# A change to a kernel

A Trainium2 kernel in Tile. Each change is traced through the code before it is run; then its result is given, and at the end why.

## The inputs

From the reference program:

~~~python
kernel_name = 'mk_decoder_preln_d1_seqx_r4_9d57a5'
~~~

The reference program's inputs, by name, type and shape:

~~~text
x: float32 [8, 256, 1024]
ctx_4096: float32 [8, 256, 1024]
L0_attn_Win: float32 [128, 1024]
L0_attn_bin: float32 [128]
L0_attn_ln1_w: float32 [4, 128]
L0_attn_ln1_b: float32 [4, 128]
L0_attn_phz_re: float32 [4, 128]
L0_attn_phz_im: float32 [4, 128]
L0_attn_lc_re: float32 [4, 128]
L0_attn_lc_im: float32 [4, 128]
L0_attn_sc_lin: float32 [4, 128]
L0_attn_ln2_w: float32 [4, 128]
L0_attn_ln2_b: float32 [4, 128]
L0_attn_W1: float32 [4, 512, 128]
L0_attn_b1: float32 [4, 512]
L0_attn_W2: float32 [4, 128, 512]
L0_attn_b2: float32 [4, 128]
L0_attn_lnl_w: float32 [128]
L0_attn_lnl_b: float32 [128]
L0_attn_Wout: float32 [1024, 128]
L0_attn_bout: float32 [1024]
L0_xattn_conv_w: float32 [1, 2, 7]
L0_xattn_bn_gamma: float32 [1]
L0_xattn_bn_beta: float32 [1]
L0_ffn_gate_w: float32 [1024, 8]
L0_ffn_expert_w: float32 [8, 1024, 1024]
~~~

## The kernel

This version passes the check below. Parts that the changes do not touch are left out, as marked.

~~~python
import contextlib
import itertools
from contextlib import ExitStack
import concourse.bass as bass
import concourse.tile as tile
from concourse import mybir
from concourse.masks import make_identity
from concourse._compat import with_exitstack
F32 = mybir.dt.float32
U8 = mybir.dt.uint8
I32 = mybir.dt.int32
AF = mybir.ActivationFunctionType
ALU = mybir.AluOpType
AX = mybir.AxisListType
P = 128
B, S, D = 8, 256, 1024
NT = B * S // P
DEPTH, DIM, DFF = 4, 128, 512
NK = D // P
NCH = 4
CT = 512
E = 8
EPS = 1e-5
TOPC = 154
DROP = S - TOPC
TILES = 4
EARLY = 2
HEADS = 2
MORE = B * S // P - TILES
HELD = 5
LISTED = 26
ALWAYS = 4
BRANCHES = 8
FAR = 1 << 20
SENT = -3.4028234663852886e38
TINY = 1e-30
TAPS = 7
PARTS = 4
GH = B * NK // PARTS
TRIALS = 5
SHARE = -0.2563
REACH = 0.6
SLOPE = 84.0
_COLS = {}
# ... lines 45 to 53 left out
NVEC = _at
@with_exitstack
def decoder_kernel(ctx: ExitStack, tc: tile.TileContext, x_t, x_rows, ctx_t, vecs, win_t, w1_t, w2_t, wout_t,
                   bout, gate_w, expert_w, out):
    nc = tc.nc
    const = ctx.enter_context(tc.tile_pool(name="const", bufs=1))
    until_routed = ctx.enter_context(ExitStack())
    xpool = ctx.enter_context(tc.tile_pool(name="x", bufs=1, side="right"))
    maskp = until_routed.enter_context(tc.tile_pool(name="mask", bufs=1, side="right"))
    statp = until_routed.enter_context(tc.tile_pool(name="stats", bufs=1, side="right"))
    w1p = until_routed.enter_context(tc.tile_pool(name="w1", bufs=1, side="right"))
    until_gates = ctx.enter_context(ExitStack())
    psum = until_gates.enter_context(tc.tile_pool(name="psum", bufs=2, space=bass.MemoryType.PSUM))
    tp_bufs, mm_bufs, st_bufs = 2, 3, 2
    def ps_tp():
        return psum.tile([P, CT], F32, tag="tp", name="ps_tp", bufs=tp_bufs)
    def ps_mm():
        return psum.tile([P, CT], F32, tag="mm", name="ps_mm", bufs=mm_bufs)
    def ps_st():
        return psum.tile([P, CT], F32, tag="st", name="ps_st", bufs=st_bufs)
    psum_cols = until_gates.enter_context(tc.tile_pool(name="psum_cols", bufs=1, space=bass.MemoryType.PSUM))
    shared = psum_cols.tile([P, 16, 32], F32, name="ps_cols")
    places = itertools.cycle(range(16))
    def ps_cols():
        return shared[:, next(places), :]
    ident = const.tile([P, P], F32, name="ident")
    make_identity(nc, ident)
    ones = const.tile([P, P], F32, name="ones")
    nc.gpsimd.memset(ones, 1.0)
    mean_x = const.tile([P, P], F32, name="mean_x")
    nc.gpsimd.memset(mean_x, 1.0 / D)
    mean_w = const.tile([P, 1], F32, name="mean_w")
    nc.gpsimd.memset(mean_w, 1.0 / DIM)
    root = const.tile([P, NT // NCH], F32, name="minus_half")
    nc.gpsimd.memset(root, -0.5)
    center = const.tile([P, P], F32, name="center")
    nc.vector.tensor_scalar(center, ident, 1.0 / DIM, None, ALU.subtract)
    eps_t = const.tile([P, 1], F32, name="eps_t")
    nc.gpsimd.memset(eps_t, EPS)
    upper = const.tile([P, P], F32, name="upper")
# ... lines 94 to 96 left out
    def numbered(name, pattern, n, base=0, step=1, pool=const):
        i = pool.tile([P, n], I32, name=f"{name}_i")
        nc.gpsimd.iota(i, pattern=pattern, base=base, channel_multiplier=step)
        f = pool.tile([P, n], F32, name=name)
        nc.gpsimd.tensor_copy(f, i)
        return f
    token = numbered("token", [[P, NT]], NT, base=P)
    ebase = numbered("ebase", [[TILES * P, E]], E, step=0)
    ejump = numbered("ejump", [[(MORE - TILES) * P, E]], E, base=(E - 1) * TILES * P, step=0)
    dram = ctx.enter_context(tc.tile_pool(name="dram", bufs=1, space=bass.MemoryType.DRAM))
    SLOTS = E * (TILES + MORE) * P
    meta = dram.tile([SLOTS + P, HELD], F32, name="meta")
    x2_rows = dram.tile([P + B * S, D], F32, name="x2_rows")
    vec = const.tile([P, NVEC], F32, name="vec")
    nc.scalar.dma_start(out=vec, in_=vecs)
    gw = const.tile([P, NK, E], F32, name="gw")
    nc.scalar.dma_start(out=gw, in_=gate_w)
    bo = const.tile([P, NK], F32, name="bo")
    nc.scalar.dma_start(out=bo, in_=bout)
    def col(name, i=0):
        at, n = _COLS[name]
        return vec[:, at + i : at + i + 1]
    def cols(name):
        at, n = _COLS[name]
        return vec[:, at : at + n]
    xs = [xpool.tile([P, NK, CT], F32, tag=f"x{c}", name=f"x{c}") for c in range(NCH)]
    mean_of = const.tile([P, NT], F32, name="mean_of")
    inv_std = const.tile([P, NT], F32, name="inv_std")
    def over_features(rs):
        rb = ps_st()
        for q in range(4):
            nc.tensor.transpose(rb[:, q * P : (q + 1) * P], rs[:, q : q + 1].to_broadcast([P, P]), ident)
        return rb
    def after(ins, others, reason):
        for o in others:
            tc.add_manual_dep(ins, o.name, mybir.DependencyInfo(
                mybir.DependencyClass.Sync, mybir.DependencyReason.DATA), reason=reason)
    with ExitStack() as early:
        tkp = early.enter_context(tc.tile_pool(name="topk", bufs=1))
        v = nc.vector
        fails = tkp.tile([P, PARTS], F32, name="fails", bufs=1)
        place = tkp.tile([P, 8], F32, name="place", bufs=1)
        for r in range(8):
            nc.gpsimd.memset(place[:, r : r + 1], float(r + 1))
        power = tkp.tile([P, GH], F32, name="power", bufs=1)
        nc.gpsimd.memset(power, 0.5)
        def signs(n):
            return float(S - 2 * n)
        def load_ctx(hb):
            ctx_h = tkp.tile([P, GH, S], F32, tag="ctx", name="ctx", bufs=2)
            for q in range(GH // 4):
                b, g = divmod(hb * (GH // 4) + q, 2)
                nc.sync.dma_start(out=ctx_h[:, 4 * q : 4 * q + 4, :].rearrange("p j c -> p (j c)"),
                                  in_=ctx_t[b, g])
            return ctx_h
        ctxs = []
        def search(hb):
            ctx_h = ctxs[hb] if hb < len(ctxs) else load_ctx(hb)
            def small(name, n=1, dt=F32):
                shape = [P, GH] if n == 1 else [P, GH, n]
                return tkp.tile(shape, dt, tag=f"tk_{name}", name=f"tk_{name}", bufs=2)
            def pair(name, dt=F32):
                return tkp.tile([P, 2, GH], dt, tag=f"tk_{name}", name=f"tk_{name}", bufs=2)
# ... lines 160 to 166 left out
            ends = tkp.tile([P, 2, 2, GH], F32, tag="tk_ends", name="tk_ends", bufs=2)
# ... lines 168 to 173 left out
            for n in range(TRIALS - 1):
                for i in range(GH):
                    junk = tkp.tile([P, S], F32, tag="tkj", name="tkj")
# ... lines 177 to 195 left out
            for i in range(GH):
                hid = tkp.tile([P, S], F32, tag="hid", name="hid")
# ... lines 198 to 203 left out
            oh, prod = small("oh", 8), small("prod", 8)
            v.tensor_tensor(oh, place.unsqueeze(1).to_broadcast([P, GH, 8]),
                            k.unsqueeze(2).to_broadcast([P, GH, 8]), ALU.is_equal)
            v.tensor_tensor(prod, oh, m8, ALU.mult)
# ... lines 208 to 223 left out
        waiting = [search(hb) for hb in range(PARTS)]
        going = []
        steps = 0
        def advance(n):
            nonlocal steps
            for _ in range(n):
                if waiting and (not going or (len(going) == 1 and steps >= 3)):
                    going.append(waiting.pop(0))
                while going:
                    one = going.pop(0)
                    if next(one, True) is None:
                        going.append(one)
                        break
                    if waiting:
                        going.append(waiting.pop(0))
                steps += 1
        smax = statp.tile([P, 2, B, NK], F32, name="smax")
        ssum = statp.tile([P, 2, B, NK], F32, name="ssum")
        def kept_and_dropped(c):
            for u in range(2):
                b = 2 * c + u
                for k in range(NK):
                    src = xs[c][:, k, u * S : (u + 1) * S]
                    comb = statp.tile([P, 2, S], F32, tag="comb", name="comb", bufs=3)
                    for st, (x0, x1, op) in enumerate(((src, mask[:, b, k, :], ALU.mult),
                                                       (src, comb[:, 0, :], ALU.subtract))):
                        nc.vector.tensor_tensor_reduce(comb[:, st, :], x0, x1, 1.0, SENT, op, ALU.max,
                                                       accum_out=smax[:, st, b, k : k + 1])
                    for st in range(2):
                        nc.scalar.activation(comb[:, st, :], comb[:, st, :], AF.Copy,
                                             accum_out=ssum[:, st, b, k : k + 1])
        def normed_x1(c):
            rb = over_features(inv_std[:, 4 * c : 4 * c + 4])
            for g in range(2):
                o = slice(4 * g, 4 * g + 4)
                nc.vector.tensor_tensor(xs[c][:, o, :], xs[c][:, o, :],
                                        rb.unsqueeze(1).to_broadcast([P, 4, CT]), ALU.mult)
        with ExitStack() as dec:
            wp = dec.enter_context(tc.tile_pool(name="wdec", bufs=1))
            w1 = w1p.tile([P, DEPTH, DFF], F32, name="w1")
            band = w1[:, 0:2, 0 : 3 * P]
            def band_tap(ch, k):
                if k == 0:
                    nc.gpsimd.memset(band[:, ch], 0.0)
                o = P + TAPS // 2 - k
                nc.vector.scalar_tensor_tensor(band[:, ch, o : o + P], ident, col("conv_w", ch * TAPS + k),
                                               band[:, ch, o : o + P], ALU.mult, ALU.add)
            w2 = wp.tile([P, DEPTH, DFF // P, DIM], F32, name="w2")
            win = wp.tile([P, NK, DIM], F32, tag="w_io", name="win")
            b1 = wp.tile([P, DEPTH * 4], F32, name="b1f")
            b2 = wp.tile([P, DEPTH], F32, name="b2f")
            turned_w = wp.tile([P, DEPTH, DIM], F32, name="turned_w")
            h = [wp.tile([P, CT], F32, tag=f"h{c}", name=f"h{c}") for c in range(NCH)]
            turn = wp.tile([P, DEPTH, 2, S], F32, name="turn")
            decay = wp.tile([P, DEPTH], F32, name="decay")
            init_a = wp.tile([P, DEPTH], F32, name="init_a")
            init_b = wp.tile([P, DEPTH], F32, name="init_b")
            lp = dec.enter_context(tc.tile_pool(name="lay", bufs=2))
            def line_tile(name):
                return lp.tile([P, CT], F32, tag="y", name=name, bufs=4)
            def columns_std(cols, out_):
                ve = lp.tile([P, 4], F32, tag="ve", name="ve", bufs=4)
                nc.vector.tensor_scalar(ve, cols[:, 0:4], EPS, None, ALU.add)
                nc.gpsimd.tensor_tensor(out_, ve, root, ALU.pow)
            def wide_inverse_std(src, out_):
                vr = ps_mm()
                for g in range(NK // 2):
                    sq = lp.tile([P, 2, CT], F32, tag="sq", name="sq")
                    nc.scalar.activation(sq, src[:, 2 * g : 2 * g + 2, :], AF.Square)
                    for k in range(2):
                        nc.tensor.matmul(out=vr, lhsT=mean_x, rhs=sq[:, k, :], start=(2 * g + k == 0),
                                         stop=(2 * g + k == NK - 1))
                line = line_tile("line")[0:1, :]
                nc.scalar.copy(line, vr[0:1, :])
                st = ps_cols()
                for q in range(4):
                    nc.tensor.transpose(st[:, q : q + 1], line[:, q * P : (q + 1) * P], ident[0:1, 0:1])
                columns_std(st, out_)
            nc.sync.dma_start(out=win, in_=win_t)
            def load_x(c):
                for g in range(2):
                    o = slice(4 * g, 4 * g + 4)
                    nc.sync.dma_start(out=xs[c][:, o, :], in_=x_t[c, :, o, :])
            rows = []
            def load_rows(c):
                r = maskp.tile([P, CT // P, D], F32, tag="mask", name="rows")
                nc.sync.dma_start(out=r, in_=x_rows[c])
                mv = lp.tile([P, 4, 2], F32, tag="mv", name="mv")
                for q in range(4):
                    st = lp.tile([P, 2, 6], F32, tag="bn", name="bn", bufs=2)
                    for g in range(2):
                        nc.vector.bn_stats(st[:, g, :], r[:, q, g * CT : (g + 1) * CT])
                    nc.vector.bn_aggr(mv[:, q, :], st)
                nc.vector.tensor_copy(mean_of[:, 4 * c : 4 * c + 4], mv[:, :, 0])
                ve = lp.tile([P, 4], F32, tag="ve", name="ve", bufs=4)
                nc.vector.tensor_scalar(ve, mv[:, :, 1], EPS, None, ALU.add)
                rs = lp.tile([P, 4], F32, tag="rs0", name="rs0", bufs=4)
                nc.gpsimd.tensor_tensor(rs, ve, root, ALU.pow)
                rows.append(rs)
            load_rows(0)
            load_x(0)
            ctxs.append(load_ctx(0))
            nc.sync.dma_start(out=w1, in_=w1_t)
            nc.sync.dma_start(out=w2, in_=w2_t)
# ... lines 328 to 330 left out
            load_x(2)
            ctxs.append(load_ctx(1))
            load_rows(3)
            load_x(3)
            zero = tkp.tile([P, S], F32, tag="hid", name="zero")
# ... lines 336 to 339 left out
            mask = maskp.tile([P, B, NK, S], U8, tag="mask", name="mask")
            v = nc.vector
            def small(name):
                return wp.tile([P, DEPTH], F32, tag=f"tab_{name}", name=name)
            powers = []
            def phases(some):
# ... lines 346 to 349 left out
                for m, (pc, ps) in enumerate(powers):
                    n = 1 << m
                    lo, hi = slice(0, n), slice(n, 2 * n)
                    tmp = lp.tile([P, 2, 2, S], F32, tag="mi", name="tab_tmp")
# ... lines 354 to 369 left out
            with tc.high_priority():
# ... lines 371 to 399 left out
                pc, ps = ur, ui
                powers.append((pc, ps))
                for n in range(1, S.bit_length() - 1):
                    c2, s2, q0 = small(f"pc{n}"), small(f"ps{n}"), small(f"pq{n}")
# ... lines 404 to 408 left out
                    pc, ps = c2, s2
                    powers.append((pc, ps))
                phases(slice(0, 1))
                mod = small("mod")
# ... lines 413 to 427 left out
            off = wp.tile([P, NK], F32, name="off")
# ... lines 429 to 435 left out
            omm = lp.tile([P, CT], F32, tag="z", name="omm")
# ... lines 437 to 440 left out
            bin_c = wp.tile([P, 1], F32, name="bin_c")
            v.tensor_copy(bin_c, bp[:, 0:1])
            def start(c):
                hps = ps_tp()
                for k in range(NK):
                    nc.tensor.matmul(out=hps, lhsT=win[:, k, :], rhs=xs[c][:, k, :],
                                     start=(k == 0), stop=(k == NK - 1))
                rb = over_features(rows[c])
                rbs = lp.tile([P, CT], F32, tag="z", name="rbs")
                nc.scalar.copy(rbs, rb)
                v.tensor_tensor(h[c], hps, rbs, ALU.mult)
                nc.scalar.activation(h[c], h[c], AF.Identity, bias=bin_c)
            start(0)
            advance(2)
            t16 = wp.tile([P, 16], F32, name="t16")
# ... lines 456 to 472 left out
            def inverse_std(src):
                sq = line_tile("sq1")
                nc.scalar.activation(sq, src, AF.Square)
                st = ps_cols()
                for q in range(4):
                    nc.tensor.matmul(out=st[:, q : q + 1], lhsT=sq[:, q * P : (q + 1) * P], rhs=mean_w,
                                     start=True, stop=True)
                rs = lp.tile([P, 4], F32, tag="rs", name="rs", bufs=4)
                columns_std(st, rs)
                return over_features(rs)
            def both(v, dims):
                return v.unsqueeze(dims).to_broadcast([P, 2, 2, S])
            def recurrence(l, c):
# ... lines 486 to 490 left out
                mi = lp.tile([P, 2, 2, S], F32, tag="mi", name="mi", bufs=2)
                nc.vector.tensor_tensor(mi, both(s, 1), both(turn[:, l], 2), ALU.mult)
                for a, ini in enumerate((init_a, init_b)):
                    for q in range(2):
                        nc.vector.tensor_tensor_scan(
# ... lines 496 to 499 left out
            def second_norm(l, c, mi):
# ... lines 501 to 509 left out
                z = lp.tile([P, CT], F32, tag="z", name="z")
                nc.vector.tensor_tensor(z, xc, rbs, ALU.mult)
                return xc, z
            def feedforward(l, c, xc, z):
                fs = []
                for f in range(DFF // P):
# ... lines 516 to 518 left out
                    ft = lp.tile([P, CT], F32, tag="f", name="f", bufs=4)
                    nc.scalar.activation(ft, fps, AF.Silu, bias=b1[:, 4 * l + f : 4 * l + f + 1])
                    fs.append(ft)
                for f, ft in enumerate(fs):
                    nc.tensor.matmul(out=xc, lhsT=w2[:, l, f, :], rhs=ft, start=False,
                                     stop=(f == DFF // P - 1), skip_group_check=True)
                nc.scalar.activation(h[c], xc, AF.Identity, bias=b2[:, l : l + 1])
            def put_out(c):
                at_c = slice(4 * c, 4 * c + 4)
                rb = inverse_std(h[c])
                z = lp.tile([P, CT], F32, tag="z", name="z")
                nc.vector.tensor_tensor(z, h[c], rb, ALU.mult)
                mq = ps_cols()
                for q in range(4):
                    nc.tensor.matmul(out=mq[:, q : q + 1], lhsT=z[:, q * P : (q + 1) * P], rhs=wo_mean,
                                     start=True, stop=True)
                mb = over_features(mean_of[:, at_c])
                zm = line_tile("zm")
                v.tensor_tensor(zm, z, mb, ALU.add)
                v.scalar_tensor_tensor(mean_of[:, at_c], mq[:, 0:4], bo_mean, mean_of[:, at_c], ALU.add,
                                       ALU.add)
                for k in range(NK):
                    op = ps_tp()
                    nc.tensor.matmul(out=op, lhsT=wo[:, k, :], rhs=zm, start=True, stop=True)
                    v.scalar_tensor_tensor(xs[c][:, k, :], op, bo[:, k : k + 1], xs[c][:, k, :], ALU.add,
                                           ALU.add)
                wide_inverse_std(xs[c], inv_std[:, at_c])
            def weights_out():
                wo = wp.tile([P, NK, DIM], F32, tag="w_io", name="wo")
# ... lines 548 to 553 left out
                wo_mean = wp.tile([P, 1], F32, name="wo_mean")
# ... lines 555 to 560 left out
                bo_mean = wp.tile([P, 1], F32, name="bo_mean")
                v.tensor_reduce(bo_mean, bp[:, 0:NK], AX.X, ALU.add)
                v.tensor_scalar(bo, bo, bo_mean, None, ALU.subtract)
                for g in range(2):
# ... lines 565 to 568 left out
                    off = lp.tile([P, CT], F32, tag="z", name="off")
# ... lines 570 to 572 left out
                return wo, wo_mean, bo_mean
            cells = [(l, c) for l in range(DEPTH) for c in range(NCH)]
            last = len(cells) - NCH
            scanned, summed = {}, {}
            for n in range(len(cells) + 4):
                if n < len(cells):
                    scanned[n] = recurrence(*cells[n])
                if n == 0:
                    phases(slice(1, DEPTH))
                if n + 1 < NCH:
                    start(n + 1)
                if n == NCH:
                    wo, wo_mean, bo_mean = weights_out()
                if 0 <= n - 1 < len(cells):
# ... lines 587 to 593 left out
                for ch in range(2):
                    for k in range(TAPS):
                        if n == (ch + 1) * NCH + 2 + k // 2:
                            band_tap(ch, k)
                if last <= n - 4:
                    kept_and_dropped(cells[n - 4][1])
        advance(PARTS * (TRIALS + 3))
        bad = tkp.tile([P, 1], F32, name="bad", bufs=1)
# ... lines 602 to 604 left out
        any_ = tkp.tile([1, 1], I32, name="any", bufs=1)
        v.tensor_copy(any_, bp[0:1, 0:1])
        wrong = nc.values_load(any_[0:1, 0:1], min_val=0, max_val=P)
    with tc.If(wrong != 0):
        with tc.tile_pool(name="slow", bufs=2) as tkp:
            for b in range(B):
                for g in range(2):
                    raw = tkp.tile([P, 4, S], F32, tag="raw", name="raw", bufs=1)
                    nc.sync.dma_start(out=raw.rearrange("p j c -> p (j c)"), in_=ctx_t[b, g])
                    t = tkp.tile([P, 4, S], F32, tag="tk", name="tk")
                    nc.scalar.mul(t, raw[:, :, ::-1], -1.0)
                    for j in range(4):
                        w = t[:, j, :]
                        left = DROP
                        while left > 0:
                            m8 = tkp.tile([P, 8], F32, tag="m8", name="m8", bufs=4)
# ... lines 621 to 625 left out
                    nc.vector.tensor_scalar(mask[:, b, 4 * g : 4 * g + 4, :], t[:, :, ::-1], SENT,
                                            None, ALU.is_gt)
        for c in range(NCH):
            kept_and_dropped(c)
    ep = ctx.enter_context(tc.tile_pool(name="route", bufs=2))
    heads = ep.tile([P, HEADS * EARLY], I32, name="heads", bufs=1)
    nc.gpsimd.iota(heads, pattern=[[TILES * P, HEADS], [P, EARLY]], base=0, channel_multiplier=1)
    ROWS = SLOTS // P + 1
    vacant_i = ep.tile([P, ROWS], I32, name="vacant_i", bufs=1)
    nc.gpsimd.iota(vacant_i, pattern=[[1, ROWS]], base=0, channel_multiplier=1)
    vacant = ep.tile([P, ROWS, HELD], F32, name="vacant", bufs=1)
    nc.gpsimd.memset(vacant, 0.0)
    nc.gpsimd.tensor_copy(vacant[:, :, 0], vacant_i)
    past = ep.tile([P, ROWS], F32, name="past", bufs=1)
    for least in (2 * P, P):
        nc.gpsimd.tensor_scalar(past, vacant[:, :, 0], float(least), -float(P), ALU.is_ge, ALU.mult)
        nc.gpsimd.tensor_tensor(vacant[:, :, 0], vacant[:, :, 0], past, ALU.add)
    empty = [nc.scalar.dma_start(out=meta.rearrange("(p r) w -> p r w", p=P), in_=vacant).ins]
    mp = ps_st()
    for k in range(NK):
        nc.tensor.matmul(out=mp[:, 0:E], lhsT=mean_x, rhs=gw[:, k, :], start=(k == 0), stop=(k == NK - 1))
    gwm = ep.tile([P, E], F32, name="gwm", bufs=1)
    nc.vector.tensor_copy(gwm, mp[:, 0:E])
    gwc = ep.tile([P, NK, E], F32, name="gwc", bufs=1)
    nc.vector.tensor_tensor(gwc, gw, gwm.unsqueeze(1).to_broadcast([P, NK, E]), ALU.subtract)
    std = ep.tile([P, NT], F32, name="std", bufs=1)
    nc.vector.reciprocal(std, inv_std)
    sp_ = ctx.enter_context(tc.tile_pool(name="slots", bufs=2))
    with tc.tile_pool(name="xattn", bufs=2) as cp:
        NC = B * NK
        for st, n in ((0, TOPC), (1, DROP)):
            nc.vector.tensor_scalar(ssum[:, st], ssum[:, st], 1.0 / S, S / n, ALU.mult, ALU.mult)
        z_ps = ps_tp()
        zv = z_ps[:, 0:P].rearrange("p (q j) -> p q j", j=NK)
        for ch, src in enumerate((smax, ssum)):
            lines = src.rearrange("p s b j -> p (s b) j")
            nc.tensor.matmul(out=zv, lhsT=band[:, ch, P : 2 * P], rhs=lines, start=(ch == 0), stop=False)
            nc.tensor.matmul(out=zv[:, :, 1:NK], lhsT=band[:, ch, 2 * P :], rhs=lines[:, :, 0 : NK - 1],
# ... lines 664 to 666 left out
        share = cp.tile([P, P], F32, name="share", bufs=1)
        nc.gpsimd.memset(share, 1.0 / (B * D))
        def by_stream(t):
            return t.rearrange("p (s r) -> p s r", s=2)
        def stream_mean(src):
            one = cp.tile([P, 2], F32, tag="one", name="one")
            nc.vector.tensor_reduce(one, by_stream(src), AX.X, ALU.add)
            mp = ps_st()
            nc.tensor.matmul(out=mp[:, 0:2], lhsT=share, rhs=one, start=True, stop=True)
            return mp[:, 0:2]
        got = cp.tile([P, 2], F32, name="got", bufs=1)
        nc.vector.tensor_copy(got, stream_mean(z_ps[:, 0:P]))
        z = cp.tile([P, P], F32, name="zc", bufs=1)
        nc.vector.tensor_tensor(by_stream(z), by_stream(z_ps[:, 0:P]), got.unsqueeze(2).to_broadcast([P, 2, NC]),
                                ALU.subtract)
        zq = cp.tile([P, P], F32, name="zq", bufs=1)
        nc.vector.tensor_tensor(zq, z, z, ALU.mult)
        sd = cp.tile([P, 2], F32, name="bn_sd", bufs=1)
        nc.scalar.activation(sd, stream_mean(zq), AF.Sqrt, bias=eps_t)
        rsd = cp.tile([P, 2], F32, name="bn_rs", bufs=1)
# ... lines 687 to 690 left out
        gT = cp.tile([P, 2, B, NK], F32, name="gT", bufs=1)
        nc.scalar.activation(gT.rearrange("p s b j -> p (s b j)"), z, AF.Sigmoid)
        gd = cp.tile([P, B, NK], F32, name="gd", bufs=1)
        nc.vector.tensor_tensor(gd, gT[:, 0], gT[:, 1], ALU.subtract)
        lg = ep.tile([P, NT, 2 * E], F32, name="lg", bufs=1)
        nc.gpsimd.memset(lg, SENT)
        pay = ep.tile([P, 2, NT, HELD], F32, name="pay", bufs=1)
        for m in range(2):
            nc.vector.tensor_copy(pay[:, m, :, 0], token)
            nc.vector.memset(pay[:, m, :, 4], float(1 - m))
        count = ep.tile([P, E], F32, name="count", bufs=1)
        TC = NT // NCH
        def grid(name, bufs=2):
            return ep.tile([P, TC, E], F32, tag=name, name=name, bufs=bufs)
        def over_experts(v):
            return v.unsqueeze(2).to_broadcast([P, TC, E])
        scatters = []
        paid = []
        written = [[] for c in range(NCH)]
        def route(c, before):
            at_c = slice(TC * c, TC * c + TC)
            mv = ep.tile([P, TC, 2], F32, tag="ts_mv", name="ts_mv")
            lrow = ps_st()
            for k in range(NK):
                nc.tensor.matmul(out=lrow[0:E, :], lhsT=gwc[:, k, :], rhs=xs[c][:, k, :], start=(k == 0),
                                 stop=(k == NK - 1))
            lline = ep.tile([E, CT], F32, tag="lline", name="lline")
            nc.scalar.copy(lline, lrow[0:E, :])
            lt = ps_st()
            for q in range(TC):
                o = slice(q * P, (q + 1) * P)
                nc.tensor.transpose(lt[:, q * E : (q + 1) * E], lline[:, o], ident[0:E, 0:E])
            nc.vector.tensor_copy(lg[:, at_c, 0:E], lt[:, 0 : TC * E].rearrange("p (q e) -> p q e", q=TC))
            m8 = ep.tile([P, TC, 8], F32, tag="top8", name="top8")
            left = ep.tile([P, TC, 2 * E], F32, tag="leftover", name="leftover")
            df, wt, sel = grid("df"), grid("wt"), grid("sel")
            for q in range(TC):
                nc.vector.max(m8[:, q, :], lg[:, TC * c + q, 0:E])
            nc.vector.tensor_tensor(df, lg[:, at_c, 0:E], m8[:, :, 0:1].to_broadcast([P, TC, E]),
                                    ALU.subtract)
            nc.vector.memset(m8[:, :, 2:8], SENT)
# ... lines 732 to 735 left out
            for q in range(TC):
                o = slice(q * E, (q + 1) * E)
                first = before is None
                nc.tensor.matmul(out=rank[:, o], lhsT=upper, rhs=sel[:, q, :], start=True, stop=first)
                if not first:
                    nc.tensor.matmul(out=rank[:, o], lhsT=ones, rhs=before, start=False, stop=True)
                upto = ep.tile([P, E], F32, tag="upto", name="upto", bufs=6)
                if first:
                    nc.vector.tensor_copy(upto, sel[:, q, :])
                else:
                    nc.vector.tensor_tensor(upto, before, sel[:, q, :], ALU.add)
                before = upto
            rank = rank[:, 0 : TC * E].rearrange("p (q e) -> p q e", q=TC)
            slot, key = grid("slot"), grid("key")
            by_e = ebase.unsqueeze(1).to_broadcast([P, TC, E])
            nc.vector.scalar_tensor_tensor(slot, rank, float(TILES * P),
                                           ejump.unsqueeze(1).to_broadcast([P, TC, E]), ALU.is_ge, ALU.mult)
            nc.vector.tensor_tensor(slot, slot, rank, ALU.add)
            nc.vector.tensor_tensor(slot, slot, by_e, ALU.add)
            nc.vector.tensor_scalar(key, sel, -float(FAR), float(FAR), ALU.mult, ALU.add)
            nc.vector.tensor_tensor(key, key, by_e, ALU.add)
            low = ep.tile([P, TC], F32, tag="low", name="low")
# ... lines 758 to 762 left out
            def of_both(m, which, what):
                prod = grid("prod")
                nc.vector.tensor_tensor(prod, which, what, ALU.mult)
                got = ep.tile([P, TC], F32, tag=f"got{m}", name=f"got{m}")
                nc.vector.tensor_reduce(got, prod, AX.X, ALU.add)
                return got
            for m, which in enumerate((isa, isb)):
                at = ep.tile([P, TC], I32, tag=f"at{m}", name=f"at{m}", bufs=NCH)
                nc.vector.tensor_copy(at, of_both(m, which, slot))
                places.append(at)
            for q in range(TC):
                i = TC * c + q
                o = slice(q * P, (q + 1) * P)
                row = ep.tile([P, D], F32, tag="row", name="row", bufs=6)
                st = ep.tile([P, 2, 6], F32, tag="ts_st", name="ts_st", bufs=4)
                for g in range(2):
                    pt = ps_tp()
                    for k in range(4):
                        nc.tensor.transpose(pt[:, k * P : (k + 1) * P], xs[c][:, 4 * g + k, o], ident)
                    nc.scalar.activation(row[:, g * CT : (g + 1) * CT], pt, AF.Identity,
                                         bias=mean_of[:, i : i + 1])
                    stats = nc.vector.bn_stats(st[:, g, :], row[:, g * CT : (g + 1) * CT]).ins
                    if c == NCH - 1:
                        after(stats, paid, "the closing tiles' payload goes first")
                nc.vector.bn_aggr(mv[:, q, :], st)
                written[c].append(nc.sync.dma_start(out=x2_rows[(i + 1) * P : (i + 2) * P, :], in_=row).ins)
            with tc.high_priority() if c == NCH - 2 else contextlib.nullcontext():
                rs = ep.tile([P, TC], F32, tag="ts_rs", name="ts_rs")
                nc.vector.tensor_scalar(rs, mv[:, :, 1], EPS, None, ALU.add)
                nc.gpsimd.tensor_tensor(rs, rs, root, ALU.pow)
                nm = ep.tile([P, TC], F32, tag="ts_nm", name="ts_nm")
                nc.vector.scalar_tensor_tensor(nm, mv[:, :, 0], -1.0, rs, ALU.mult, ALU.mult)
                for m, what in enumerate((rs, nm)):
                    nc.vector.tensor_copy(pay[:, :, at_c, 2 + m], what.unsqueeze(1).to_broadcast([P, 2, TC]))
                nc.vector.tensor_tensor(df, df, over_experts(rs), ALU.mult)
                nc.scalar.activation(df, df, AF.Exp)
                nc.vector.tensor_tensor(wt, sel, df, ALU.mult)
                tot = ep.tile([P, TC], F32, tag="tot", name="tot")
                nc.vector.tensor_reduce(tot, wt, AX.X, ALU.add)
                nc.vector.reciprocal(tot, tot)
                nc.vector.tensor_tensor(wt, wt, over_experts(tot), ALU.mult)
                for m, which in enumerate((isa, isb)):
                    paid[:] = [nc.vector.tensor_copy(pay[:, m, at_c, 1], of_both(2 + m, which, wt)).ins]
            for q in range(TC):
                for m, at in enumerate(places):
                    move = nc.gpsimd.indirect_dma_start(
                        out=meta, out_offset=bass.IndirectOffsetOnAxis(ap=at[:, q : q + 1], axis=0),
                        in_=pay[:, m, TC * c + q, :], in_offset=None, bounds_check=SLOTS - 1,
                        oob_is_err=False).ins
                    for other in scatters:
                        tc.declare_no_dep(move, other, reason="distinct slots")
                    after(move, empty, "vacant first")
                    scatters.append(move)
                    written[c].append(move)
            return before
        until_gates.close()
        tp_bufs, mm_bufs, st_bufs = 3, 2, 3
        psum = ctx.enter_context(tc.tile_pool(name="psum_rows", bufs=2, space=bass.MemoryType.PSUM))
        def gated(c):
            sb = over_features(std[:, TC * c : TC * c + TC])
            for u in range(2):
                b = 2 * c + u
                for g in range(2):
                    gate = cp.tile([P, 4, S], F32, tag="gate", name="gate", bufs=4)
# ... lines 827 to 834 left out
        before = None
        gated(0)
        for c in range(NCH):
            if c + 1 < NCH:
                gated(c + 1)
            before = route(c, before)
            total = ps_st()
            if c == NCH - 2:
                nc.tensor.matmul(out=total[:, 0:E], lhsT=ones, rhs=before, start=True, stop=True)
                spare = ep.tile([P, E], F32, name="spare", bufs=1)
                nc.vector.tensor_scalar(spare, total[:, 0:E], -1.0 / P, float(EARLY), ALU.mult, ALU.add)
                upto = ep.tile([P, E], F32, name="upto_spare", bufs=1)
                nc.vector.scalar_tensor_tensor(upto, spare, 0.0, before, ALU.max, ALU.add)
# ... lines 848 to 851 left out
    wpool = ctx.enter_context(tc.tile_pool(name="wnext", bufs=1))
    tb = ctx.enter_context(tc.tile_pool(name="list", bufs=1))
    holders = itertools.cycle([(xpool, ("x0", "x1")), (xpool, ("x2", "x3"))])
    def weight_tiles(holder=None):
        pool, tags = holder or next(holders)
        return [pool.tile([P, NK, CT], F32, tag=tag, name=f"w_{tag}") for tag in tags]
    def load_weights(e):
        ws = weight_tiles()
        for g, w in enumerate(ws):
            for kh in range(2):
                h = NK // 2
                nc.sync.dma_start(
                    out=w[:, kh * h : (kh + 1) * h, :],
                    in_=expert_w[e, kh * h * P : (kh + 1) * h * P, g * CT : (g + 1) * CT].rearrange(
                        "(k p) o -> p k o", p=P))
        return [[ws[g][:, k, :] for g in range(2)] for k in range(NK)]
    def gather_weights(rows, holder=None):
        ws = weight_tiles(holder)
        by_k = []
        for k in range(NK):
            w = ws[k // 4][:, 2 * (k % 4) : 2 * (k % 4) + 2, :]
            nc.gpsimd.indirect_dma_start(
                out=w.rearrange("p g o -> p (g o)"), out_offset=None,
                in_=expert_w.rearrange("e k o -> (e k) o"),
                in_offset=bass.IndirectOffsetOnAxis(ap=rows[:, k : k + 1], axis=0),
                bounds_check=E * D - 1)
            by_k.append([w[:, g, :] for g in range(2)])
        return by_k
    def not_after(ins, others):
        for o in others:
            tc.declare_no_dep(ins, o, reason="tokens and slots of other chunks")
    ROWS_THEN = P + (NCH - 1) * CT
    def gathered(token, tag="src", bufs=4, apart=(), into=None):
        src = sp_.tile([P, D], F32, tag=tag, name="src", bufs=bufs)
        read = nc.gpsimd.indirect_dma_start(
            out=src, out_offset=None, in_=x2_rows[0:ROWS_THEN, :] if apart else x2_rows,
            in_offset=bass.IndirectOffsetOnAxis(ap=token, axis=0),
            bounds_check=(ROWS_THEN if apart else P + B * S) - 1).ins
        not_after(read, apart)
        if into is not None:
            into.append(src)
            return read
        return src
    def apply(ws, src, token, held, apart=()):
        weight, scale, shift, first = held
        xn = sp_.tile([P, D], F32, tag="xn", name="xn", bufs=2)
        nc.scalar.activation(xn, src, AF.Identity, bias=shift, scale=scale)
        y = sp_.tile([P, D], F32, tag="y", name="y", bufs=3)
        nc.scalar.mul(y, src, first)
        xT = sp_.tile([P, D], F32, tag="xT", name="xT", bufs=2)
        for g in range(2):
            tp = ps_tp()
            for k in range(4):
                kk = 4 * g + k
                nc.tensor.transpose(tp[:, k * P : (k + 1) * P], xn[:, kk * P : (kk + 1) * P], ident)
            if g == 0:
                nc.scalar.copy(xT[:, 0:CT], tp)
            else:
                nc.vector.tensor_copy(xT[:, CT:D], tp)
        for g in range(2):
            op = ps_mm()
            for k in range(NK):
                nc.tensor.matmul(out=op, lhsT=xT[:, k * P : (k + 1) * P], rhs=ws[k][g], start=(k == 0),
                                 stop=(k == NK - 1))
            o = slice(g * CT, (g + 1) * CT)
            nc.vector.scalar_tensor_tensor(y[:, o], op, weight, y[:, o], ALU.mult, ALU.add)
        added = nc.gpsimd.indirect_dma_start(
            out=out[0:ROWS_THEN, :] if apart else out,
            out_offset=bass.IndirectOffsetOnAxis(ap=token, axis=0), in_=y, in_offset=None,
            bounds_check=(ROWS_THEN if apart else P + B * S) - 1, compute_op=ALU.add).ins
        not_after(added, apart)
    v = nc.vector
    def tokens_of(slot, apart=(), behind=()):
        got = sp_.tile([P, HELD], F32, tag="got", name="got", bufs=EARLY * HEADS + ALWAYS + 2)
        read = nc.gpsimd.indirect_dma_start(
            out=got, out_offset=None, in_=meta, in_offset=bass.IndirectOffsetOnAxis(ap=slot, axis=0),
            bounds_check=SLOTS + P - 1).ins
        not_after(read, apart)
        after(read, [m for m in scatters if m not in apart], "slots filled")
        after(read, behind, "another tile's rows first")
        token = sp_.tile([P, 1], I32, tag="token", name="token_x", bufs=EARLY * HEADS + ALWAYS + 2)
        v.tensor_copy(token, got[:, 0:1])
        return token, [got[:, m : m + 1] for m in range(1, HELD)]
    latest = written[NCH - 1]
    slots_, rows_of, asked = [], [], []
    for n in range(HEADS * EARLY):
        slots_.append(tokens_of(heads[:, n : n + 1], latest, asked[n - 2 : n - 1] if n > 1 else ()))
        if n > 0:
            asked.append(gathered(slots_[n - 1][0], apart=latest, into=rows_of))
    gathered(slots_[-1][0], apart=latest, into=rows_of)
    early = [(n // EARLY, job, src) for n, (job, src) in enumerate(zip(slots_, rows_of))]
    head_ws = [load_weights(e) for e in range(HEADS)]
    for e, job, src in early:
        apply(head_ws[e], src, *job, apart=latest)
    FIRST = E * TILES
    filled = ep.tile([FIRST, P, HELD], F32, name="filled", bufs=1)
    fetch = nc.sync.dma_start(out=filled, in_=meta[0 : FIRST * P].rearrange("(j p) w -> j p w", p=P)).ins
    after(fetch, scatters, "slots filled")
    tp = ps_st()
    for m in range(HELD):
        nc.tensor.transpose(tp[:, m * FIRST : (m + 1) * FIRST], filled[:, :, m], ident[0:FIRST, 0:FIRST])
    to = ep.tile([P, FIRST], I32, name="to", bufs=1)
    v.tensor_copy(to, tp[:, 0:FIRST])
    held = ep.tile([P, HELD - 1, FIRST], F32, name="held", bufs=1)
    v.tensor_copy(held.rearrange("p m j -> p (m j)"), tp[:, FIRST : HELD * FIRST])
    AHEAD = 3
    jobs = [(to[:, j : j + 1], [held[:, m, j : j + 1] for m in range(HELD - 1)]) for j in range(FIRST)]
    order = []
    for e in [HEADS - 1] + list(range(HEADS, E)) + list(range(HEADS - 1)):
        order += [(e, j) for j in range(e * TILES + (EARLY if e < HEADS else 0), (e + 1) * TILES)]
        m = e - (E - ALWAYS)
        if 0 <= m < ALWAYS:
            order.append((E + m, FIRST + m))
    srcs = [gathered(jobs[j][0]) for e, j in order[:AHEAD]]
    expert = numbered("expert", [[1, E], [0, MORE]], E * MORE, step=0, pool=tb)
    further = numbered("further", [[1, E * MORE]], E * MORE, base=-MORE * E, step=0, pool=tb)
# ... lines 968 to 971 left out
    M = E * MORE
    some = tb.tile([P, E, MORE], F32, name="some")
    v.tensor_tensor(some, count.unsqueeze(2).to_broadcast([P, E, MORE]),
                    limit.unsqueeze(1).to_broadcast([P, E, MORE]), ALU.is_gt)
    some = some.rearrange("p e i -> p (e i)")
    number = tb.tile([P, M], F32, name="number")
    v.tensor_tensor_scan(number, ones[:, 0:1].to_broadcast([P, M]), some, 0.0, ALU.mult, ALU.add)
    length = tb.tile([P, 1], I32, name="length")
    v.tensor_copy(length, number[:, M - 1 : M])
    found = tb.tile([P, 2, LISTED], F32, name="found")
    for m, what in enumerate((further, expert)):
        which = tb.tile([P, M], F32, name=f"which{m}")
        v.tensor_tensor(which, some, what, ALU.mult)
        for h in range(2):
            n = LISTED // 2
            part = slice(h * n, (h + 1) * n)
            hit = tb.tile([P, n, M], F32, tag="hit", name="hit")
            v.tensor_tensor(hit, number.unsqueeze(1).to_broadcast([P, n, M]),
                            listed[:, part].unsqueeze(2).to_broadcast([P, n, M]), ALU.is_equal)
            v.tensor_tensor(hit, hit, which.unsqueeze(1).to_broadcast([P, n, M]), ALU.mult)
            v.tensor_reduce(found[:, m, part], hit, AX.X, ALU.add)
    at = tb.tile([P, LISTED], F32, name="at")
    v.scalar_tensor_tensor(at, found[:, 0, :], float(P), lane, ALU.mult, ALU.add)
    v.tensor_scalar(at, at, float(SLOTS), None, ALU.add)
    slots = tb.tile([P, LISTED], I32, name="slots")
    v.tensor_copy(slots, at)
    rowf = tb.tile([P, LISTED, NK], F32, name="rowf")
    v.scalar_tensor_tensor(rowf, found[:, 1, :].unsqueeze(2).to_broadcast([P, LISTED, NK]), float(D),
                           feature.rearrange("p (j k) -> p j k", k=NK), ALU.mult, ALU.add)
    rows = tb.tile([P, LISTED, NK], I32, name="rows")
    v.tensor_copy(rows, rowf)
    for m in range(ALWAYS):
        jobs.append(tokens_of(slots[:, m : m + 1]))
    ws, holds = head_ws[HEADS - 1], HEADS - 1
    for n, (e, j) in enumerate(order):
        if holds != e:
            ws = load_weights(e) if e < E else gather_weights(rows[:, e - E, :])
            holds = e
        if n + AHEAD < len(order):
            srcs.append(gathered(jobs[order[n + AHEAD][1]][0]))
        apply(ws, srcs[n], *jobs[j])
    def fetched(slot, row, holder=None, place=("src", 4)):
        token, held = tokens_of(slot)
        ws = gather_weights(row, holder)
        return ws, gathered(token, *place), token, held
    ready = fetched(slots[:, ALWAYS : ALWAYS + 1], rows[:, ALWAYS, :], (wpool, ("next0", "next1")), ("src_next", 1))
    n = nc.values_load(length[0:1, 0:1], min_val=0, max_val=LISTED)
    with ExitStack() as nest:
        for m in range(ALWAYS, BRANCHES):
            nest.enter_context(tc.If(n > m))
            apply(*(ready if m == ALWAYS else fetched(slots[:, m : m + 1], rows[:, m, :])))
        nest.enter_context(tc.If(n > BRANCHES))
        with tc.For_i(BRANCHES, LISTED) as m:
            slot = tb.tile([P, 1], I32, tag="slot1", name="slot1")
            v.tensor_copy(slot, slots[:, bass.ds(m, 1)])
            row = tb.tile([P, NK], I32, tag="row1", name="row1")
            v.tensor_copy(row, rows[:, bass.ds(m, 1), :].rearrange("p a k -> p (a k)"))
            apply(*fetched(slot, row))
def _laid_out(i):
    import numpy as np
# ... lines 1032 to 1034 left out
    def put(name, value):
        at, n = _COLS[name]
        vec[:, at : at + n] = value
# ... lines 1038 to 1047 left out
    return {
        "x_t": i["x"].reshape(NCH, CT, NK, P).transpose(0, 3, 2, 1),
        "x_rows": i["x"].reshape(NCH, CT // P, P, D).transpose(0, 2, 1, 3),
        "ctx_t": ctx_t.reshape(B, 2, P, 4 * S),
        "vecs": vec,
# ... lines 1053 to 1060 left out
def kernel(**inputs):
# ... lines 1062 to 1068 left out
    for name, a in _laid_out(inputs).items():
        a = _np.ascontiguousarray(a)
        arrays[f"in_{name}_dram"] = a
        args.append(nc.dram_tensor(f"in_{name}_dram", a.shape, _mybir.dt.from_np(a.dtype), kind="ExternalInput").ap())
    args.append(nc.dram_tensor("out_0_dram", (B * S + P, D), F32, kind="ExternalOutput").ap())
# ... lines 1074 to 1078 left out
~~~

## The check

Each version is built for the chip and then run in the instruction-level simulator with its race detector on. The run must end, and the outputs must be finite and agree with the reference within bounds. A version can fail by a data race, a semaphore race, a deadlock, NaN or inf, wrong values, a read of memory that it has not written, or a refusal by the build. The simulator fills memory that was never written with NaN and refuses most reads of bytes that still belong to an earlier tile. Tile gives a tile its slot at its first write; tiles of one tag take their slots in the order in which the code first writes them, while other ready work may be reordered; a deadlock over slots is found when the kernel is built.

## Change 1, to the kernel above

~~~diff
--- before.py
+++ after.py
@@ -705,7 +705,6 @@
         def over_experts(v):
             return v.unsqueeze(2).to_broadcast([P, TC, E])
         scatters = []
-        paid = []
         written = [[] for c in range(NCH)]
         def route(c, before):
             at_c = slice(TC * c, TC * c + TC)
@@ -781,9 +780,7 @@
                         nc.tensor.transpose(pt[:, k * P : (k + 1) * P], xs[c][:, 4 * g + k, o], ident)
                     nc.scalar.activation(row[:, g * CT : (g + 1) * CT], pt, AF.Identity,
                                          bias=mean_of[:, i : i + 1])
-                    stats = nc.vector.bn_stats(st[:, g, :], row[:, g * CT : (g + 1) * CT]).ins
-                    if c == NCH - 1:
-                        after(stats, paid, "the closing tiles' payload goes first")
+                    nc.vector.bn_stats(st[:, g, :], row[:, g * CT : (g + 1) * CT])
                 nc.vector.bn_aggr(mv[:, q, :], st)
                 written[c].append(nc.sync.dma_start(out=x2_rows[(i + 1) * P : (i + 2) * P, :], in_=row).ins)
             with tc.high_priority() if c == NCH - 2 else contextlib.nullcontext():
@@ -802,7 +799,7 @@
                 nc.vector.reciprocal(tot, tot)
                 nc.vector.tensor_tensor(wt, wt, over_experts(tot), ALU.mult)
                 for m, which in enumerate((isa, isb)):
-                    paid[:] = [nc.vector.tensor_copy(pay[:, m, at_c, 1], of_both(2 + m, which, wt)).ins]
+                    nc.vector.tensor_copy(pay[:, m, at_c, 1], of_both(2 + m, which, wt))
             for q in range(TC):
                 for m, at in enumerate(places):
                     move = nc.gpsimd.indirect_dma_start(
@@ -881,18 +878,15 @@
         for o in others:
             tc.declare_no_dep(ins, o, reason="tokens and slots of other chunks")
     ROWS_THEN = P + (NCH - 1) * CT
-    def gathered(token, tag="src", bufs=4, apart=(), into=None):
+    def gathered(token, tag="src", bufs=4, apart=()):
         src = sp_.tile([P, D], F32, tag=tag, name="src", bufs=bufs)
         read = nc.gpsimd.indirect_dma_start(
             out=src, out_offset=None, in_=x2_rows[0:ROWS_THEN, :] if apart else x2_rows,
             in_offset=bass.IndirectOffsetOnAxis(ap=token, axis=0),
             bounds_check=(ROWS_THEN if apart else P + B * S) - 1).ins
         not_after(read, apart)
-        if into is not None:
-            into.append(src)
-            return read
         return src
-    def apply(ws, src, token, held, apart=()):
+    def apply(ws, src, token, held, apart=(), halves=None):
         weight, scale, shift, first = held
         xn = sp_.tile([P, D], F32, tag="xn", name="xn", bufs=2)
         nc.scalar.activation(xn, src, AF.Identity, bias=shift, scale=scale)
@@ -915,31 +909,34 @@
                                  stop=(k == NK - 1))
             o = slice(g * CT, (g + 1) * CT)
             nc.vector.scalar_tensor_tensor(y[:, o], op, weight, y[:, o], ALU.mult, ALU.add)
+            if halves is not None:
+                nc.gpsimd.indirect_dma_start(
+                    out=out.rearrange("n (g o) -> (n g) o", g=2),
+                    out_offset=bass.IndirectOffsetOnAxis(ap=halves[:, g : g + 1], axis=0), in_=y[:, o],
+                    in_offset=None, bounds_check=2 * (P + B * S) - 1, compute_op=ALU.add)
+        if halves is not None:
+            return
         added = nc.gpsimd.indirect_dma_start(
             out=out[0:ROWS_THEN, :] if apart else out,
             out_offset=bass.IndirectOffsetOnAxis(ap=token, axis=0), in_=y, in_offset=None,
             bounds_check=(ROWS_THEN if apart else P + B * S) - 1, compute_op=ALU.add).ins
         not_after(added, apart)
     v = nc.vector
-    def tokens_of(slot, apart=(), behind=()):
+    def tokens_of(slot, apart=()):
         got = sp_.tile([P, HELD], F32, tag="got", name="got", bufs=EARLY * HEADS + ALWAYS + 2)
         read = nc.gpsimd.indirect_dma_start(
             out=got, out_offset=None, in_=meta, in_offset=bass.IndirectOffsetOnAxis(ap=slot, axis=0),
             bounds_check=SLOTS + P - 1).ins
         not_after(read, apart)
         after(read, [m for m in scatters if m not in apart], "slots filled")
-        after(read, behind, "another tile's rows first")
         token = sp_.tile([P, 1], I32, tag="token", name="token_x", bufs=EARLY * HEADS + ALWAYS + 2)
         v.tensor_copy(token, got[:, 0:1])
         return token, [got[:, m : m + 1] for m in range(1, HELD)]
     latest = written[NCH - 1]
-    slots_, rows_of, asked = [], [], []
+    early = []
     for n in range(HEADS * EARLY):
-        slots_.append(tokens_of(heads[:, n : n + 1], latest, asked[n - 2 : n - 1] if n > 1 else ()))
-        if n > 0:
-            asked.append(gathered(slots_[n - 1][0], apart=latest, into=rows_of))
-    gathered(slots_[-1][0], apart=latest, into=rows_of)
-    early = [(n // EARLY, job, src) for n, (job, src) in enumerate(zip(slots_, rows_of))]
+        job = tokens_of(heads[:, n : n + 1], latest)
+        early.append((n // EARLY, job, gathered(job[0], apart=latest)))
     head_ws = [load_weights(e) for e in range(HEADS)]
     for e, job, src in early:
         apply(head_ws[e], src, *job, apart=latest)
@@ -1013,7 +1010,10 @@
     def fetched(slot, row, holder=None, place=("src", 4)):
         token, held = tokens_of(slot)
         ws = gather_weights(row, holder)
-        return ws, gathered(token, *place), token, held
+        halves = sp_.tile([P, 2], I32, tag="halves", name="halves", bufs=EARLY * HEADS + ALWAYS + 2)
+        for g in range(2):
+            v.tensor_scalar(halves[:, g : g + 1], token, 2, g, ALU.mult, ALU.add)
+        return ws, gathered(token, *place), token, held, (), halves
     ready = fetched(slots[:, ALWAYS : ALWAYS + 1], rows[:, ALWAYS, :], (wpool, ("next0", "next1")), ("src_next", 1))
     n = nc.values_load(length[0:1, 0:1], min_val=0, max_val=LISTED)
     with ExitStack() as nest:
~~~

### Trace

1. The diff, hunk by hunk.
 - Hunk 1 drops the Python list `paid`; it names no memory.
 - Hunk 2 drops the manual edge from chunk 3's `bn_stats` to `paid`. The tile `st` (tag "ts_st", bufs 4) and `row` (bufs 6) are the same.
 - Hunk 3 keeps the copy into `pay[:, m, at_c, 1]` but no longer records it.
 - Hunk 4 drops `into` from `gathered` and adds `halves=None` to `apply`.
 - Hunk 5 adds two half-row accumulating scatters through `out.rearrange("n (g o) -> (n g) o", g=2)` and an early return. It drops `behind` and reorders the four early fetches: `got`, `token` (bufs 10) and `src` (bufs 4).
 - Hunk 6 adds the `halves` tile, [P, 2] I32, bufs 10 in `sp_`, and two `tensor_scalar`s. `fetched` now returns six values.

2. Does any read depend on the removed edge `after(stats, paid, ...)`? `bn_stats` for c = 3 reads `row[:, g * CT : (g + 1) * CT]`, written by the ScalarE activation just above, and writes `st[:, g, :]`. `paid` held the last copy into `pay[:, 1, 8:12, 1]` for chunk 2. The two instructions share no bytes. The readers of `pay` are the scatters `in_=pay[:, m, TC * c + q, :]`, whose data dependency on the copy is tracked from the operands. The edge only set an order between unrelated VectorE work. `paid` has no remaining use in the printed lines: its definition, its test and its assignment all go together.

3. Can dropping that edge close a slot cycle? "ts_st" is first written for q = 0..3 per chunk in code order, before and after. In chunk 3, `row` tiles 12..15 reuse six slots, which are released by the `x2_rows` DMA and `bn_stats`; neither waits on anything later in chunk 3. Taking an edge out of a graph adds no cycle, and the first-write order of the tags is as it was.

4. The early fetches. Formerly: tokens 0, tokens 1, gather 0, tokens 2 (behind gather 0), gather 1, tokens 3 (behind gather 1), gather 2, gather 3. Now: tokens 0, gather 0, tokens 1, gather 1, tokens 2, gather 2, tokens 3, gather 3. Tags: `got` slots 0..3 in both; `src` slots 0..3 in both. The later `srcs = [gathered(jobs[j][0]) for e, j in order[:AHEAD]]` needs `src` slot 0 again, freed by the first early `apply`, which stands earlier in the code. That `apply` needs `head_ws[0]` in "x0","x1", freed once chunk routing has read xs; none of this waits on a later gather.

5. Did `behind` order a read of `meta` against a write? Its edge was from a `meta` gather to an `x2_rows` gather two tiles before. Against `meta` writes the order comes from `after(read, [m for m in scatters if m not in apart], "slots filled")`, still present; each scatter has `after(move, empty, "vacant first")`. The scatters of chunk 3 were left unordered with these reads before as well, through `not_after(read, apart)`. Could `behind` have carried such an order by another route? Gather n-2 itself has `not_after(read, apart)` with the same `latest`, so it waits on none of chunk 3's writes and could hand on no such order. Nothing is lost.

6. The list `early`. It was `(n // EARLY, job, src)` with job `(token, held)`; it is still a triple with `job = tokens_of(...)` and `gathered(job[0], apart=latest)`. `apply(head_ws[e], src, *job, apart=latest)` gives `halves=None`, so the full-row scatter runs there and in the `order` loop.

7. Argument binding for `fetched`. It returns `ws, src, token, held, (), halves`; `apply(ws, src, token, held, apart=(), halves=None)` binds them in that order. Both callers use `apply(*...)`, and `ready` is the same six-tuple.

8. Who writes `halves` before it is read? For g = 0, 1: `v.tensor_scalar(halves[:, g : g + 1], token, 2, g, ALU.mult, ALU.add)`. `token` is written by `v.tensor_copy(token, got[:, 0:1])` in `tokens_of`, before. Both columns are written for all 128 partitions, and the scatter for g reads column g. VectorE computes in fp32, exact below 2^24, as the Trainium skill's VectorE page gives it. The largest token is 128 + 2048 - 1 = 2175: 2·2175 + 1 = 4351. The integer immediates 2, 0 and 1 act as 2.0, 0.0 and 1.0; a zero add is harmless. Same-engine read-after-write on `token` is a hazard on that page, but Tile derives the semaphore.

9. The half-row view. `out` is (B·S + P, D) = [2176, 1024] contiguous. Splitting D into g = 2, o = 512 and merging n with g gives [4352, 512], step 512. Row 2t + g starts at element 1024t + 512g, the g-th half of row t. The bound 2·2176 - 1 = 4351 equals the greatest index, so no legal row is dropped. `in_=y[:, o]` is [128, 512], with o = 0:512 or 512:1024, matching the row. The form "merged axis 0 with an indirect offset" already occurs in `gather_weights`.

10. Duplicate destinations within one DMA? The DMA page warns that a repeated index in an accumulating scatter keeps one addend. Tokens routed to one expert are distinct. For vacant slots `vacant[:, :, 0]` is p + r reduced below 128, consecutive slots mostly getting successive values as they did for the full-row form. The map t → 2t + g is one to one, so no new repetition appears, and vacant targets stay in rows 0..127 of `out`.

11. Overlap of accumulates. The same page says another accumulate that lands between the read and the write of one is lost unless a semaphore wait separates them. In one `apply`, g = 0 touches even half-rows and g = 1 odd ones, disjoint in fact. Against the previous tile's add of the same token, all accesses name `out`; the new ones carry no `declare_no_dep`, so the tracked ranges overlap and Tile orders them. The early adds named `out[0:ROWS_THEN, :]`, which lies inside that range.

12. `y` while the first half is being sent. The g = 0 scatter reads `y[:, 0:512]`; the next `scalar_tensor_tensor` writes `y[:, 512:1024]`, disjoint. `nc.scalar.mul(y, src, first)` wrote the whole of y earlier. The slot of `y` (bufs 3) is released after both scatters, since the release depends on all accessors. PSUM is unchanged: `op` is one bank, evacuated by VectorE.

13. Control flow. Trips: `ready` (m = 4) computes its `halves` outside the If and reads them within; its token and held already cross that way. m = 5, 6, 7 make three more tiles; the For_i body makes one, five in all against 10 slots. With five tiles there is no wrap. By default a body in For_i ends in a full barrier, so iteration m = 25 reuses the tile after 24 has drained. Space grows by ten tiles of 8 data bytes per partition; the pool total cannot be formed from the printed lines.

14. Neighbours on GpSimd: two scatters replace one, each waiting for its own `scalar_tensor_tensor`. The second depends on matmuls for g = 1, which need `ws` and `xT`, already gathered and computed before. No instruction ahead of it on the queue waits on it.

15. Weighing. `_laid_out`, `kernel`, `route` and `gated` are partly left out, but no changed line rests on the missing parts. The removed edges were ordering hints between accesses without shared bytes. The riskiest new access is the accumulating scatter through `out.rearrange("n (g o) -> (n g) o", g=2)`; it is closed by the index `2·token + g` with bound 4351 and by the absence of any no-dep declaration on it. What remains is how the builder takes integer immediates and tracks the rearranged view. The forecast is that the version passes.

Verdict before the run: it passes the check (chance of passing: 84 in 100).

### Result

The version passed the check.

## Why change 1 passed

A near version deadlocked:

~~~text
DeadlockException: Deadlock detected!
Tile halves_9733 (needed by I-9700, BassTileConditionalBlock from kernel.py::1029) is waiting for a slot of tag 'halves' (without tag= or offset=, a tile's tag is its name) of pool 'slots' (bufs=2); only 1 of that tag's slots is held (by halves_9635), but this control-flow block can't start until as many are free as its body uses.
If the tiles on a line above must be live at the same time, raise bufs= for their tag or give some of them another tag.
  line 1084, in kernel: with _tile.TileContext(nc) as tc:
~~~

From that version to this one (the hunks that bear on the fault; 7 others are left out):

~~~diff
--- before.py
+++ after.py
@@ -1021,5 +1011,5 @@
         token, held = tokens_of(slot)
         ws = gather_weights(row, holder)
-        halves = sp_.tile([P, 2], I32, tag="halves", name="halves")
+        halves = sp_.tile([P, 2], I32, tag="halves", name="halves", bufs=EARLY * HEADS + ALWAYS + 2)
         for g in range(2):
             v.tensor_scalar(halves[:, g : g + 1], token, 2, g, ALU.mult, ALU.add)
~~~

The easiest place to break was the new `halves` tile that `ready` holds. `ready = fetched(...)` writes it before the first `tc.If(n > m)`; its scatters read it inside that block, so its slot stays occupied when the next `tc.If` nested in that block must start. The body calls `fetched` for m = 5, 6 and 7 and once in the `For_i`, so it writes four more `halves` tiles.

The near version gave no `bufs=`, and pool `slots` has `bufs=2`. Its message names the conditional block I-9700, `halves_9635` as the only holder, and the rule that the block "can't start until as many are free as its body uses". One slot was free. The holder is likely `ready`'s tile.

The line that keeps this right is `bufs=EARLY * HEADS + ALWAYS + 2`: 2·2 + 4 + 2 = 10, one held and nine free against at most four. `got` and `token` have the same count, and `ready`'s rows have their own tag "src_next". The other hunks of change 1 remove ordering edges, reorder the early fetches or add the half-row scatters; the message points at none of them.

The rule comes from the message. How the builder counts nested bodies is not printed.

The trace in hindsight. Step 13 decided it: "five in all against 10 slots" recounts as one for `ready`, three for m = 5, 6, 7, and one in the loop, and it saw that `halves` is made outside the If and read within. It reasoned from wrap, however, and did not state the rule that a conditional block needs its slots free before it starts; step 15 ranked the scatter view as riskiest instead. Step 10 can be made exact: ROWS is 129, so a vacant slot holds its number modulo 128, and an aligned tile has no repeats. Step 11 relied on Tile's tracking of the rearranged `out`, and step 15 left that and the integer immediates open; the run shows that the build takes both, but whether `n` exceeded 4, so that the simulator ran the half-row scatters, is not printed. Chip behaviour: not run.

To carry over. When a change adds a tile that is written before nested conditional blocks and read in the outer one, check that its tag has slots for the held tile plus those the inner blocks write, and do not rely on the pool's default `bufs`.
